# A change to a kernel

A Trainium2 kernel in raw Bass. Each change is traced through the code before it is run; then its result is given, and at the end why.

## The inputs

The reference program's inputs, by name, type and shape:

~~~text
x: float32 [1, 2048, 256]
ctx_1024: float32 [1, 1601, 256]
g_xattn: float32 [1]
g_ffn: float32 [1]
L0_xattn_Wq: float32 [256, 32]
L0_xattn_bq: float32 [32]
L0_xattn_Wk: float32 [256, 32]
L0_xattn_bk: float32 [32]
L0_xattn_Wv: float32 [256, 32]
L0_xattn_bv: float32 [32]
L0_xattn_Wo: float32 [32, 256]
L0_xattn_bo: float32 [256]
L0_ffn_router_w: float32 [256, 8]
L0_ffn_router_b: float32 [8]
L0_ffn_w1: float32 [8, 256, 1024]
L0_ffn_b1: float32 [8, 1024]
L0_ffn_w2: float32 [8, 1024, 256]
L0_ffn_b2: float32 [8, 256]
~~~

## The kernel

This version passes the check below. Parts that the changes do not touch are left out, as marked.

~~~python
from contextlib import ExitStack
import numpy as np
import concourse.bass as bass
from concourse import mybir
F32 = mybir.dt.float32
F32R = mybir.dt.float32r
BF16 = mybir.dt.bfloat16
F16 = mybir.dt.float16
I32 = mybir.dt.int32
U32 = mybir.dt.uint32
ALU = mybir.AluOpType
ACT = mybir.ActivationFunctionType
AX = mybir.AxisListType
P = 128
S = 2048
D = 256
KEYS = 1601
NH = 8
HD = 4
E = 8
TOPK = 512
FF = 1024
EPS = 1e-5
SCALE = 1.0 / np.sqrt(np.float32(D / NH))
QT = S // P
NC = 4
CT = QT // NC
CW = CT * P
NKT = -(-KEYS // P)
FULLKT = KEYS // P
KREST = KEYS - FULLKT * P
HG = 4
NG = NH // HG
KB = [(0, 512), (512, 512), (1024, 512), (1536, KREST)]
NKB = len(KB) * NG
MAXW = 401
MAXSTEP = 400
HALVES = CT * HG * 2
KROW_M = 24
BITS = 30
DIGIT = 3
WAYS = 1 << DIGIT
STEPS = BITS // DIGIT
TURNS = 2
BIG = 4096.0
KD = D // P
NF = FF // P
UP_BANKS = (3, 4)
NT = TOPK // P
C_ID, C_LOW, C_GRP = 0, 128, 256
C_MASK = 384
C_HEAD = 389
C_PT = 393
C_ONE = C_PT + 2 * QT
C_ALL = C_ONE + 128
C_IOTA = C_ALL
C_END = C_IOTA + TOPK
# ... lines 58 to 79 left out
def build(nc, x, ctxt, g_x, g_f, Wq, bq, Wk, bk, Wv, bv, Wo, bo, rw, rb, w1, b1, w2, b2, cf, cdigits, out, x2d):
# ... lines 81 to 88 left out
    with es:
        def sb(name, shape, dt=F32):
            return es.enter_context(nc.sbuf_tensor(name, shape, dt))
        def sem(name):
            return es.enter_context(nc.semaphore(name))
        cst = sb("cst", [P, C_END])
        digits = sb("digits", [P, STEPS, WAYS], I32)
        ident = cst[:, C_ID:C_ID + P]
# ... lines 97 to 101 left out
        gates = sb("gates", [P, 2])
        tg = sb("tg", [P, 2])
# ... lines 104 to 113 left out
        def ar(name, shape, dt=F32):
            return arena.enter_context(nc.sbuf_tensor(name, shape, dt))
        kpad = ar("kpad", [P, NH, KEYS], BF16)
        vp = ar("vp", [P, NKT, NG, HG, 32])
# ... lines 118 to 120 left out
        xn = ar("xn", [P, CT, D])
        xnT = ar("xnT", [P, KD, CW])
# ... lines 123 to 135 left out
        wv_sb = ar("wv_sb", [P, KD, 32])
        bias_sb = ar("bias_sb", [1, 3 * 32])
# ... lines 138 to 154 left out
        with nc.sbuf_tensor("ctx_sb", [P, NKT, D], F32) as ctx_sb, nc.sbuf_tensor("ctxT", [P, KD, KEYS], F32) as ctxT:
# ... lines 156 to 198 left out
        ps = es.enter_context(nc.psum_tensor("ps", [P, 8, 512], F32))
        PV, JOB = 6, 7
        job = ps[:, JOB, :]
        s_cst, s_wts, s_gate, s_rwts, s_b1, s_b2 = [sem(n) for n in ("consts_in", "weights_in", "gates_in", "router_in", "b1_in", "b2_in")]
        s_x = [sem(f"x_in{c}") for c in range(NC)]
        s_ctx = [sem(f"ctx_in{c}") for c in range(4)]
        s_zero, s_wrep, s_tg, s_bob, s_bf = [sem(n) for n in ("zeroed", "weights_spread", "tanh_done", "bo_scaled", "consts_cast")]
        s_biasp, s_bias = sem("bias_psum"), sem("bias_ready")
        s_ct, s_ctt = sem("ctx_transposed"), sem("ctx_taken")
        s_kp = sem("k_projected")
        s_v, s_vp = sem("v_projected"), sem("v_ready")
        s_st1, s_mv1, s_ve1, s_rs1, s_xn = [sem(n) for n in ("ln1_stats", "ln1_mean_var", "ln1_var_eps", "ln1_rstd", "ln1_out")]
        s_st2, s_mv2, s_ve2, s_rs2, s_x2 = [sem(n) for n in ("ln2_stats", "ln2_mean_var", "ln2_var_eps", "ln2_rstd", "ln2_out")]
        s_xb = sem("x_plus_bo")
        s_T, s_Tt, s_Q = sem("xn_transposed"), sem("xn_taken"), sem("q_projected")
        s_xf, s_c1, s_t1, s_c2, s_rows, s_kpad0, s_kpad1 = [sem(n) for n in (
            "qk_biased", "qk_high", "qk_rest", "qk_middle", "qk_rows", "k_padded_group0", "k_padded_group1")]
# ... lines 216 to 232 left out
        s_W2, s_bi, s_eo, s_put = sem("down_done"), sem("b2_added"), sem("expert_out"), sem("rows_added")
        block = es.enter_context(nc.Block())
        def kt_rows(kt):
            return P if kt < FULLKT else KREST
        def at_least(eng, s, n):
            if isinstance(n, int) and n <= 0:
                return
            eng.wait_ge(s, n)
        def apart(eng, s, n):
            at_least(eng, s, n)
            if not isinstance(n, int):
                eng.nop(nofuse=True)
        LEAD = 2
        def halves_of(kt, ahead):
            span = range(HALVES * (kt + LEAD) // NKT, HALVES * (kt + LEAD + 1) // NKT)
            return [(1 + n // HALVES, n % HALVES) for n in span if 1 + n // HALVES <= ahead]
        EARLY = HALVES * LEAD // NKT
        PLACE = NKT - LEAD
        J_OT, J_BACK, J_XN, J_WO, J_Q = 1, 2, (3, 4), (5, 7), (6, 8)
        J_X2, J_R, J_L = (3, 4), 6, 8
        FIRST_SPLITS = (3, 8, 13, 18, 23)
        BLOCKS = [("k", j, 0) for j in range(4)] + [("q", 0, 0)] + [("k", j, 1) for j in range(4)] + [("q", 0, 1)]
        ROWS_OF_UNIT = (BLOCKS.index(("q", 0, 0)) + 1, BLOCKS.index(("q", 0, 1)) + 1)
        @block.sync
        def _(sp):
            sp.sem_inc(s_x2st, 16)
            sp.dma_start(cst[:, :], cf).then_inc(s_cst, 16)
            for t, w in ((wk_sb, Wk), (wq_sb, Wq), (wv_sb, Wv)):
                sp.dma_start(t[:, :, :], w.rearrange("(k p) n -> p k n", p=P)).then_inc(s_wts, 16)
            for j, b in enumerate((bq, bk, bv)):
                sp.dma_start(bias_sb[0:1, 32 * j:32 * j + 32], b.rearrange("(o n) -> o n", o=1)).then_inc(s_wts, 16)
            for j in range(3):
                sp.dma_start(ctx_sb[:, 4 * j:4 * j + 4, :], ctx_v[:, 4 * j:4 * j + 4, :]).then_inc(s_ctx[j], 16)
                if j == 0:
                    sp.dma_start(xs[:, 0:CT, :], x_v[:, 0:CT, :]).then_inc(s_x[0], 16)
            sp.dma_start(ctx_sb[0:KREST, FULLKT, :], ctxt[0, FULLKT * P:KEYS, :]).then_inc(s_ctx[3], 16)
            for c in range(1, NC):
                sp.dma_start(xs[:, CT * c:CT * c + CT, :], x_v[:, CT * c:CT * c + CT, :]).then_inc(s_x[c], 16)
            for j, g in enumerate((g_x, g_f)):
                sp.dma_start(gates[:, j:j + 1], g.partition_broadcast(P)).then_inc(s_gate, 16)
            sp.dma_start(bob[:, :], bo.partition_broadcast(P)).then_inc(s_gate, 16)
            sp.dma_start(wo_sb[:, :], Wo).then_inc(s_rwts, 16)
            sp.dma_start(rw_sb[:, :, :], rw.rearrange("(k p) e -> p k e", p=P)).then_inc(s_rwts, 16)
            sp.dma_start(rb_sb[:, :], rb.rearrange("(e o) -> e o", o=1)).then_inc(s_rwts, 16)
            sp.dma_start(digits[:, :, :], cdigits).then_inc(s_rwts, 16)
            sp.dma_start(b1_sb[:, :], b1.rearrange("e (f p) -> (e f) p", p=P)).then_inc(s_b1, 16)
            sp.dma_start(b2b[:, :, :], b2.rearrange("e h -> (e h)").partition_broadcast(P)).then_inc(s_b2, 16)
            sp.dma_start(w1raw[:, :, :], w1_v[:, 0, :, :]).then_inc(s_w1in, 16)
            sp.dma_start(w2raw[:, :, :], w2_v[:, 0, :, :]).then_inc(s_w2in, 16)
            with sp.Fori(0, NC) as c:
                sp.wait_ge(s_x1, 2 * c + 2)
                sp.dma_start(out_v[:, bass.ts(c, CT), :], xs[:, bass.ts(c, CT), :]).then_inc(s_out1, 16)
                sp.wait_ge(s_x2, c + 1)
                sp.dma_start(x2_v[:, bass.ts(c, CT), :], x2[:, :, :]).then_inc(s_x2st, 16)
            with sp.Fori(1, E) as e:
                sp.wait_ge(s_w1h, e)
                sp.wait_ge(s_w1l, e)
                sp.dma_start(w1raw[:, :, :], w1_v[:, bass.ds(e, 1), :, :]).then_inc(s_w1in, 16)
                sp.wait_ge(s_w2h, 4 * e)
                sp.wait_ge(s_w2l, e)
                sp.dma_start(w2raw[:, :, :], w2_v[:, bass.ds(e, 1), :, :]).then_inc(s_w2in, 16)
            sp.wait_ge(s_out1, 16 * NC)
            sp.wait_ge(s_x2st, 16 * (NC + 1))
            sp.wait_ge(s_put, 16 * NT * E)
        @block.gpsimd
        def _(pool):
            nc.gpsimd.memset(mhalfp[:, :], -0.5)
            nc.gpsimd.memset(wqr[:, :, :, :], 0.0)
            nc.gpsimd.memset(wkr[:, :, :, :], 0.0)
            nc.gpsimd.memset(bqkr[:, :, :], 0.0).then_inc(s_zero, 1)
            nc.gpsimd.memset(mparts[:, :, :, :], 0.0).then_inc(s_zero, 1)
            nc.gpsimd.memset(vp[:, :, :, :, :], 0.0).then_inc(s_zero, 1)
            def rstd(c, mv, rs, s_mv, s_ve, s_rs):
                apart(pool, s_mv, c + 1)
                nc.gpsimd.tensor_scalar(rs[:, :], mv[:, :, 1], EPS, None, ALU.add).then_inc(s_ve, 1)
                apart(pool, s_ve, c + 1)
                nc.gpsimd.tensor_tensor(rs[:, :], rs[:, :], mhalfp[:, :], ALU.pow).then_inc(s_rs, 1)
            def add_bo(c):
                apart(pool, s_xn, c + 1)
                nc.gpsimd.tensor_tensor(xs[:, bass.ts(c, CT), :], xs[:, bass.ts(c, CT), :],
                                        bob[:, :].unsqueeze(1).to_broadcast([P, CT, D]), ALU.add).then_inc(s_xb, 1)
# ... lines 314 to 316 left out
            def chunk(i, last, first):
                if not last:
                    rstd(i + 1, mv1, rstd1, s_mv1, s_ve1, s_rs1)
                    add_bo(i + 1)
                if not first:
                    rstd(i - 1, mv2, rstd2, s_mv2, s_ve2, s_rs2)
            chunk(0, False, True)
            with pool.Fori(1, NC - 1) as i:
                chunk(i, False, False)
            chunk(NC - 1, True, False)
            rstd(NC - 1, mv2, rstd2, s_mv2, s_ve2, s_rs2)
            def w1_low(e):
                pool.wait_ge(s_w1h, e + 1)
                nc.gpsimd.tensor_tensor(w1l[:, :, :], w1raw[:, :, :], w1h[:, :, :].bitcast(F32), ALU.subtract).then_inc(s_w1l, 1)
            def w2_low(e):
                apart(pool, s_w2h, 4 * (e + 1))
                nc.gpsimd.tensor_tensor(w2l[:, :, :], w2raw[:, :, :], w2h[:, :, :].bitcast(F32), ALU.subtract).then_inc(s_w2l, 1)
            def gather(e):
                apart(pool, s_idx, e + 1)
                nc.gpsimd.tensor_copy(idx_get[:, :], idx_new[:, :]).then_inc(s_ig, 1)
                apart(pool, s_tr, KD * e)
                apart(pool, s_ig, e + 1)
                for t in range(NT):
                    nc.gpsimd.indirect_dma_start(
                        out=toks[:, t, :], out_offset=None, in_=x2d,
                        in_offset=bass.IndirectOffsetOnAxis(ap=idx_get[:, t:t + 1], axis=0)).then_inc(s_gat, 16)
            def keep_put(e):
                at_least(pool, s_put, 16 * NT * e)
                apart(pool, s_im, e + 1)
                nc.gpsimd.tensor_copy(idx_put[:, :], idx_mid[:, :]).then_inc(s_ip, 1)
                apart(pool, s_ip, e + 1)
            def keep_mid(e):
                apart(pool, s_gat, 16 * NT * (e + 1))
                nc.gpsimd.tensor_copy(idx_mid[:, :], idx_get[:, :]).then_inc(s_im, 1)
                apart(pool, s_im, e + 1)
            def scatter(e):
                for t in range(NT):
                    apart(pool, s_eo, NT * e + t + 1)
                    nc.gpsimd.indirect_dma_start(
                        out=out_rows, out_offset=bass.IndirectOffsetOnAxis(ap=idx_put[:, t:t + 1], axis=0),
                        in_=eo[:, t, :], in_offset=None, compute_op=ALU.add).then_inc(s_put, 16)
# ... lines 358 to 361 left out
            keep_mid(0)
            gather(1)
            pool.wait_ge(s_out1, 16 * NC)
            def expert(e, more, more2):
                if more:
                    w1_low(e + 1)
                keep_put(e)
                if more:
                    keep_mid(e + 1)
                if more2:
                    gather(e + 2)
                scatter(e)
                if more:
                    w2_low(e + 1)
            expert(0, True, True)
            with pool.Fori(1, E - 2) as e:
                expert(e, True, True)
            expert(E - 2, True, False)
            expert(E - 1, False, False)
        @block.scalar
        def _(act):
            act.wait_ge(s_gate, 48)
            nc.scalar.activation(tg[:, :], gates[:, :], ACT.Tanh).then_inc(s_tg, 1)
            def take(dst, src, s):
                return nc.scalar.activation(dst, src, ACT.Copy).then_inc(s, 1)
            def qk_bias(n, half, kind, g, w, bank, s_ready, cnt_ready):
                col = NG * (kind == "k") + g
                bias = biasqk[:, col:col + 1]
                act.wait_ge(s_ready, cnt_ready)
                at_least(act, s_t1, n)
                nc.scalar.activation(c1[:, 0:w], ps[:, bank, 0:w], ACT.Identity, bias=bias).then_inc(s_c1, 1)
                nc.scalar.activation(xf[:, half, 0:w], ps[:, bank, 0:w], ACT.Identity, bias=bias).then_inc(s_xf, 1)
            for j in range(4):
                for k in range(KD):
                    n = KD * j + k
                    act.wait_ge(s_ct, n + 1)
                    w = KB[j][1]
                    take(ctxT[:, k, 512 * j:512 * j + w], ps[:, n % 4, 0:w], s_ctt)
                if j == 1:
                    act.wait_ge(s_bias, 1)
                if j >= 1:
                    qk_bias(j - 1, (j - 1) % 2, "k", 0, KB[j - 1][1], 4 + (j - 1) % 2, s_kp, j)
            qk_bias(3, 1, "k", 0, KB[3][1], 5, s_kp, 4)
            for k in range(KD):
                act.wait_ge(s_T, k + 1)
                take(xnT[:, k, :], job, s_Tt)
            qk_bias(4, 0, "q", 0, CW, JOB, s_Q, 1)
            def pad_k1(j):
                lo, w = KB[j]
                act.wait_ge(s_rows, 5 + j + 1)
                for hh in range(HG):
                    last = nc.scalar.activation(kpad[:, HG + hh, lo:lo + w], krows[:, 0:w], ACT.Copy,
                                                scale=cst[:, C_HEAD + hh:C_HEAD + hh + 1])
                last.then_inc(s_kpad1, 1)
            for j in range(4):
                qk_bias(5 + j, (5 + j) % 2, "k", 1, KB[j][1], j % 2, s_kp, 4 + j + 1)
                if j >= 1:
                    pad_k1(j - 1)
            qk_bias(9, 1, "q", 1, CW, JOB, s_Q, 2)
            pad_k1(3)
            def exps(c, g, kt, i0):
                w = kt_rows(kt)
                step = NKT * (2 * c + g) + kt
                par = (NKT * g + kt) % 2
                for hh in range(HG):
                    act.wait_ge(s_sc, HG * step + hh + 1)
                    if hh == 0:
                        at_least(act, s_pv, step - 1)
                    nc.scalar.activation(probs[0:w, par, hh, :], ps[0:w, hh % 2, :], ACT.Exp,
                                         scale=float(SCALE)).then_inc(s_ex, 1)
            def take_o(u, g):
                act.wait_ge(s_pv, NKT * (u + 1))
                take(osb[:, g, :], ps[:, PV, :], s_o)
            def take_N(c, bank=JOB):
                act.wait_ge(s_N, c + 1)
                take(onT[:, :], ps[0:NH * HD, bank, :], s_Nt)
            def take_X(c, k, bank=JOB):
                act.wait_ge(s_X, KD * c + k + 1)
                take(x2T[:, k, :], ps[:, bank, :], s_Xt)
            def take_R(c):
                act.wait_ge(s_R, c + 1)
                nc.scalar.activation(lgT[:, :], ps[0:E, JOB, :], ACT.Identity, bias=rb_sb[:, :]).then_inc(s_lgT, 1)
            def chunk(i, first, last):
                for g in range(NG):
                    for kt in range(NKT):
                        exps(i, g, kt, i)
                        if kt == 0 and not (first and g == 0):
                            take_o(2 * i + g - 1, (g - 1) % 2)
                        if g == 0 and not first and kt == J_BACK:
                            take_N(i - 1)
                        if g == 0 and not last:
                            if kt in J_XN:
                                k = J_XN.index(kt)
                                act.wait_ge(s_T, KD * (i + 1) + k + 1)
                                take(xnT[:, k, :], job, s_Tt)
                            if kt in J_Q:
                                k = J_Q.index(kt)
                                n = NKB + NG * (i + 1) + k
                                qk_bias(n, k, "q", k, CW, JOB, s_Q, NG * (i + 1) + k + 1)
                        if g == 1 and not first:
                            if kt in J_X2:
                                take_X(i - 1, J_X2.index(kt))
                            if kt == J_R:
                                take_R(i - 1)
            chunk(0, True, False)
            with act.Fori(1, NC - 1) as i:
                chunk(i, False, False)
            chunk(NC - 1, False, True)
            take_o(2 * NC - 1, 1)
            def w1_high(e):
                act.wait_ge(s_w1in, 16 * (e + 1))
                take(w1h[:, :, :], w1raw[:, :, :], s_w1h)
            def w2_high(e, piece):
                act.wait_ge(s_w2in, 16 * (e + 1))
                a = 2 * piece
                take(w2h[:, a:a + 2, :], w2raw[:, a:a + 2, :], s_w2h)
            take_N(NC - 1, 2)
            for k in range(KD):
                take_X(NC - 1, k, k)
            take_R(NC - 1)
            act.wait_ge(s_rd, 1)
            nc.scalar.activation(rex[:, :, :], rex[:, :, :], ACT.Exp).then_inc(s_re, 1)
            w1_high(0)
            for piece in range(4):
                w2_high(0, piece)
            def rows_high(e):
                for k in range(KD):
                    act.wait_ge(s_tr, KD * e + k + 1)
                    take(tokh[:, k, :], ps[:, 1 + k, :], s_th)
            rows_high(0)
            def expert(e, more):
                for f in range(NF):
                    n = NF * e + f
                    bank = UP_BANKS[f % 2]
                    act.wait_ge(s_W1, n + 1)
                    at_least(act, s_hl, n - 1)
                    bias = b1T[:, bass.ds(n, 1)]
                    nc.scalar.activation(h1h[:, f, :], ps[:, bank, :], ACT.Relu, bias=bias).then_inc(s_hh, 1)
                    nc.scalar.activation(hf[:, f % 2, :], ps[:, bank, :], ACT.Relu, bias=bias).then_inc(s_hf, 1)
                    if 1 <= f <= 4 and not (isinstance(e, int) and e == 0):
                        w2_high(e, f - 1)
                if more:
                    w1_high(e + 1)
                    rows_high(e + 1)
                for t in range(NT):
                    n = NT * e + t
                    act.wait_ge(s_bi, n + 1)
                    if t == 0:
                        at_least(act, s_put, 16 * NT * e)
                    nc.scalar.activation(eo[:, t, :], biased[:, t % 2, :], ACT.Copy,
                                         scale=gall[:, bass.ds(e, 1), t]).then_inc(s_eo, 1)
# ... lines 513 to 517 left out
        def _(dve):
            chain = [0]
            def link(ins):
                chain[0] += 1
                ins.then_inc(s_dve, 1)
                dve.wait_ge(s_dve, chain[0])
            dve.wait_ge(s_cst, 16)
            dve.wait_ge(s_zero, 1)
            dve.wait_ge(s_wts, 96)
            for w, r in ((wk_sb, wkr), (wq_sb, wqr)):
# ... lines 528 to 540 left out
            nc.vector.tensor_scalar(biasqk[:, NG:2 * NG], job[:, NG:2 * NG], cst[:, C_MASK + 4:C_MASK + 5], None,
                                    ALU.add).then_inc(s_bias, 1)
            def ln_stats(c, src, st, mv, s_st, s_mv):
                for t in range(CT):
                    last = nc.vector.bn_stats(st[:, t, :], src(t))
                last.then_inc(s_st, 1)
                apart(dve, s_st, c + 1)
                for t in range(CT):
                    last = nc.vector.bn_aggr(mv[:, t, :], st[:, t, :])
                last.then_inc(s_mv, 1)
            def ln_apply(c, src, dst, mv, rs, s_rs, s_done):
                dve.wait_ge(s_rs, c + 1)
                for t in range(CT):
                    last = nc.vector.tensor_scalar(dst[:, t, :], src(t), mv[:, t, 0:1], rs[:, t:t + 1], ALU.subtract, ALU.mult)
                last.then_inc(s_done, 1)
            def xs_tile(c):
                return lambda t: xs[:, bass.ds(CT * c + t, 1), :]
            def ln1_stats(c):
                ln_stats(c, xs_tile(c), stats1, mv1, s_st1, s_mv1)
            def ln1_apply(c):
                at_least(dve, s_T, KD * c)
                ln_apply(c, xs_tile(c), xn, mv1, rstd1, s_rs1, s_xn)
            def ln2_stats(c):
                apart(dve, s_x1, 2 * c + 2)
                ln_stats(c, xs_tile(c), stats2, mv2, s_st2, s_mv2)
            def ln2_apply(c):
                dve.wait_ge(s_x2st, 16 * (c + 1))
                ln_apply(c, xs_tile(c), x2, mv2, rstd2, s_rs2, s_x2)
            def split(n, half, w, mask, dst):
                dve.wait_ge(s_c1, n + 1)
                dve.wait_ge(s_xf, n + 1)
                nc.vector.scalar_tensor_tensor(t1[:, 0:w], c1[:, 0:w], cst[:, C_MASK + mask:C_MASK + mask + 1], xf[:, half, 0:w],
                                               ALU.mult, ALU.add).then_inc(s_t1, 1)
                dve.wait_ge(s_t1, n + 1)
                nc.vector.tensor_copy(c2[:, 0:w], t1[:, 0:w]).then_inc(s_c2, 1)
                dve.wait_ge(s_c2, n + 1)
                nc.vector.scalar_tensor_tensor(dst, c2[:, 0:w], cst[:, C_MASK + mask + 1:C_MASK + mask + 2], t1[:, 0:w],
                                               ALU.mult, ALU.add).then_inc(s_rows, 1)
            dve.wait_ge(s_x[0], 16)
            ln1_stats(0)
            ln1_apply(0)
            for j in range(4):
# ... lines 583 to 585 left out
                for hh in range(HG):
                    last = nc.vector.tensor_scalar(kpad[:, hh, lo:lo + w], krows[:, 0:w],
                                                   cst[:, C_HEAD + hh:C_HEAD + hh + 1], None, ALU.mult)
                last.then_inc(s_kpad0, 1)
            split(4, 0, CW, 0, qrows[:, 0, 0:CW])
            def max_half(u, j):
                dve.wait_ge(s_mm, HALVES * u + j + 1)
                b = 2 + 2 * (j % 2)
                nc.vector.tensor_reduce(mhalf[:, j:j + 1], ps[:, b:b + 2, 0:MAXW], AX.XY, ALU.max).then_inc(s_mr, 1)
            def max_parts(u):
                dve.wait_ge(s_mr, HALVES * (u + 1))
                nc.vector.tensor_reduce(nmax[:, :], mhalf[:, :].rearrange("p (n h) -> p n h", h=2), AX.X, ALU.max,
                                        negate=True).then_inc(s_nm, 1)
                dve.wait_ge(s_nm, u + 1)
                at_least(dve, s_mpl, u)
                nm = nmax[:, :].rearrange("p (t h) -> p t h", h=HG)
                nc.vector.tensor_copy(mparts[:, :, :, KROW_M], nm).then_inc(s_mhi, 1)
                dve.wait_ge(s_mhi, u + 1)
                nc.vector.tensor_tensor(mparts[:, :, :, KROW_M + 1], nm, mparts[:, :, :, KROW_M], ALU.subtract).then_inc(s_mp, 1)
            def q_full(u, c, g):
                dve.wait_ge(s_mpl, u + 1)
                at_least(dve, s_sc, HG * NKT * (u - 1))
                nc.vector.tensor_tensor(qfull[:, g, :], job, qrows[:, g, bass.ts(c, CW)], ALU.add).then_inc(s_qf, 1)
            def normalise(u, c, g):
                sums = job.rearrange("p (t h r) -> p t h r", t=CT, h=HG)
                dve.wait_ge(s_S, u + 1)
                nc.vector.reciprocal(rec[:, :, :], sums[:, :, :, HD]).then_inc(s_rec, 1)
                if g == 0:
                    at_least(dve, s_N, c)
                dve.wait_ge(s_rec, u + 1)
                nc.vector.tensor_tensor(on[:, :, g, :, :], sums[:, :, :, 0:HD],
                                        rec[:, :, :].unsqueeze(3).to_broadcast([P, CT, HG, HD]), ALU.mult).then_inc(s_on, 1)
            def residual(c, j, bank=JOB):
                dve.wait_ge(s_W, 2 * c + j + 1)
                dve.wait_ge(s_xb, c + 1)
                rows = xs[:, bass.ds(CT * c + 2 * j, 2), :]
                nc.vector.scalar_tensor_tensor(rows, ps[:, bank, :].rearrange("p (t d) -> p t d", t=2), tg[:, 0:1], rows,
                                               ALU.mult, ALU.add).then_inc(s_x1, 1)
            def take_L(c, bank=JOB):
                dve.wait_ge(s_L, c + 1)
                nc.vector.tensor_copy(lg[:, bass.ts(c, CT), :], ps[:, bank, 0:CT * E].rearrange("p (t e) -> p t e", e=E)).then_inc(s_lg, 1)
            dve.wait_ge(s_zero, 2)
            for j in range(HALVES):
                max_half(0, j)
                if j == 1:
                    nc.vector.tensor_copy(ident_bf[:, :], ident)
                    nc.vector.tensor_copy(low_bf[:, :], cst[:, C_LOW:C_LOW + P])
                    nc.vector.tensor_copy(grp_bf[:, :], cst[:, C_GRP:C_GRP + P])
                    nc.vector.tensor_copy(ones_bf[:, :], cst[:, C_ONE:C_ONE + P])
                    nc.vector.tensor_copy(iota_h[:, :], cst[:, C_IOTA:C_IOTA + TOPK]).then_inc(s_bf, 1)
                if j in FIRST_SPLITS:
                    b = FIRST_SPLITS.index(j)
                    if b < 4:
                        at_least(dve, s_kpad1, b)
                        split(5 + b, (5 + b) % 2, KB[b][1], 2, krows[:, 0:KB[b][1]])
                    else:
                        split(9, 1, CW, 0, qrows[:, 1, 0:CW])
                if j == 12:
                    dve.wait_ge(s_v, 1)
                    dve.wait_ge(s_zero, 3)
                    nc.vector.tensor_copy(vp[:, 0:FULLKT, :, :, 0:HD].rearrange("p k g h d -> p k (g h) d"),
                                          ps[:, PV, 0:32 * FULLKT].rearrange("p (k h d) -> p k h d", h=NH, d=HD))
                    nc.vector.tensor_copy(vp[0:KREST, FULLKT, :, :, 0:HD].rearrange("p g h d -> p (g h) d"),
                                          ps[0:KREST, PV, 32 * FULLKT:32 * NKT].rearrange("p (h d) -> p h d", d=HD))
                    nc.vector.memset(vp[:, :, :, :, HD:HD + 1].rearrange("p k g h d -> p (k g h) d"), 1.0).then_inc(s_vp, 1)
                if j == 20:
                    dve.wait_ge(s_tg, 1)
                    nc.vector.tensor_scalar(bob[:, :], bob[:, :], tg[:, 0:1], None, ALU.mult).then_inc(s_bob, 1)
            max_parts(0)
            q_full(0, 0, 0)
            for j in range(EARLY):
                max_half(1, j)
            def chunk(i, first, last):
                for g in range(NG):
                    u = 2 * i + g
                    ahead = (1 - g) if last else 2
                    for kt in range(NKT):
                        if kt == PLACE + 1 and ahead:
                            q_full(u + 1, i + g, (g + 1) % 2)
                        for du, j in halves_of(kt, ahead):
                            if (du, j) == (1, HALVES - 1):
                                max_half(u + 1, j)
                                max_parts(u + 1)
                            else:
                                max_half(u + du, j)
                        if kt == J_OT and not (first and g == 0):
                            normalise(u - 1, i + g - 1, (g - 1) % 2)
                        if g == 0 and not last:
                            if kt == 0:
                                if first:
                                    for c in range(1, NC):
                                        dve.wait_ge(s_x[c], 16)
                                ln1_stats(i + 1)
                            if kt == 2:
                                ln1_apply(i + 1)
                            if kt in J_Q:
                                k = J_Q.index(kt)
                                split(NKB + NG * (i + 1) + k, k, CW, 0, qrows[:, k, bass.ts(i + 1, CW)])
                        if g == 0 and not first:
                            if kt in J_WO:
                                residual(i - 1, J_WO.index(kt))
                            if kt == 9:
                                ln2_stats(i - 1)
                            if kt == 11:
                                ln2_apply(i - 1)
                        if g == 1 and not first and kt == J_L:
                            take_L(i - 1)
            chunk(0, True, False)
            with dve.Fori(1, NC - 1) as i:
                chunk(i, False, False)
            chunk(NC - 1, False, True)
            c = NC - 1
            normalise(2 * NC - 1, c, 1)
# ... lines 699 to 713 left out
            nc.vector.memset(onesw[:, :], 1.0)
            nc.vector.tensor_copy(dat[:, :, :, 0:2], cst[:, C_PT:C_PT + 2 * QT].rearrange("p (t j) -> p t j", j=2)
                                  .unsqueeze(1).to_broadcast([P, E, QT, 2]))
            dve.wait_ge(s_re, 1)
# ... lines 718 to 741 left out
            chain[0] = base + 3 * STEPS
            nc.vector.tensor_scalar(dthr[:, :], ident, thr[:, :].bitcast(F32), None, ALU.mult).then_inc(s_dthr, 1)
            dve.wait_ge(s_thrb, 1)
            sc_flat = score[:, :, :].rearrange("p e t -> p (e t)")
# ... lines 746 to 768 left out
            def onehots(e, ts):
                for t in ts:
                    if t == 0:
                        at_least(dve, s_sl, e)
                    ins = nc.vector.tensor_scalar(onehot[:, t, :], iota_h[:, :], pos[:, bass.ds(QT * e + t, 1)], None, ALU.is_equal)
                    if t == QT - 1:
                        ins.then_inc(s_oh, 1)
            s_slot = s_dve
            ch = chain[0]
            def slots(e):
                dve.wait_ge(s_sl, e + 1)
                nc.vector.tensor_copy(slot[:, :, :], ps[:, 0, 0:5 * NT].rearrange("p (t j) -> p t j", j=5)).then_inc(s_slt, 1)
                dve.wait_ge(s_slt, e + 1)
                at_least(dve, s_ig, e)
                nc.vector.scalar_tensor_tensor(idx_new[:, :], slot[:, :, 0], float(QT), slot[:, :, 1], ALU.mult, ALU.add).then_inc(s_idx, 1)
                nc.vector.tensor_tensor(gsum[:, :], slot[:, :, 2], slot[:, :, 3], ALU.add).then_inc(s_dve, 1)
                dve.wait_ge(s_dve, ch + 2 * e + 1)
                nc.vector.tensor_tensor(gsum[:, :], gsum[:, :], slot[:, :, 4], ALU.add).then_inc(s_dve, 1)
                dve.wait_ge(s_dve, ch + 2 * e + 2)
                nc.vector.tensor_scalar(gall[:, bass.ds(e, 1), :], gsum[:, :].unsqueeze(1), tg[:, 1:2], None, ALU.mult)
            def rows_low(e):
                for k in range(KD):
                    dve.wait_ge(s_th, KD * e + k + 1)
                    nc.vector.tensor_tensor(tokl[:, k, :], ps[:, 1 + k, :], tokh[:, k, :].bitcast(F32), ALU.subtract).then_inc(s_tl, 1)
# ... lines 793 to 798 left out
            def expert(e, more, more2):
                for f in range(NF):
                    n = NF * e + f
                    dve.wait_ge(s_hf, n + 1)
                    nc.vector.tensor_tensor(h1l[:, f, :], hf[:, f % 2, :], h1h[:, f, :].bitcast(F32), ALU.subtract).then_inc(s_hl, 1)
                    if more2:
                        onehots(e + 2, range(3 * f, min(3 * f + 3, QT)))
                if more2:
                    slots(e + 2)
                if more:
                    rows_low(e + 1)
                for t in range(NT):
                    n = NT * e + t
                    dve.wait_ge(s_W2, n + 1)
                    at_least(dve, s_eo, n - 1)
                    nc.vector.tensor_tensor(biased[:, t % 2, :].unsqueeze(1), ps[:, 5 + t % 2, 0:D].unsqueeze(1),
                                            b2b[:, bass.ds(e, 1), :], ALU.add).then_inc(s_bi, 1)
            expert(0, True, True)
            with dve.Fori(1, E - 2) as e:
                expert(e, True, True)
            expert(E - 2, True, False)
            expert(E - 1, False, False)
        @block.tensor
        def _(pe):
            mm = nc.tensor.matmul
            pe.wait_ge(s_wrep, 1)
            for j in range(2 * NG):
                last = mm(job[:, j:j + 1], bqkr[:, j, :], cst[0:1, C_ONE:C_ONE + 1], start=True, stop=True)
            last.then_inc(s_biasp, 1)
            def k_project(j, g):
                lo, w = KB[j]
                n = 5 * g + j
                pe.wait_ge(s_ctt, KD * (4 if g else j + 1))
                at_least(pe, s_xf, 5 * g + j - 1 if j >= 2 else 0)
                for k in range(KD):
                    last = mm(ps[:, (0 if g else 4) + j % 2, 0:w], wkr[:, k, g, :], ctxT[:, k, lo:lo + w], start=(k == 0), stop=(k == KD - 1))
                last.then_inc(s_kp, 1)
            def transpose_xn(c, k):
                pe.wait_ge(s_xn, c + 1)
                for t in range(CT):
                    last = nc.tensor.transpose(job[:, P * t:P * t + P], xn[:, t, P * k:P * k + P], ident)
                last.then_inc(s_T, 1)
            def q_project(c, g):
                pe.wait_ge(s_Tt, KD * (c + 1))
                for k in range(KD):
                    last = mm(job, wqr[:, k, g, :], xnT[:, k, :], start=(k == 0), stop=(k == KD - 1))
                last.then_inc(s_Q, 1)
            for j in range(4):
                for k in range(KD):
                    n = KD * j + k
                    pe.wait_ge(s_ctx[j], 16)
                    at_least(pe, s_ctt, n - 3)
                    for t in range(4 if j < 3 else 1):
                        w = kt_rows(4 * j + t)
                        last = nc.tensor.transpose(ps[:, n % 4, P * t:P * t + w], ctx_sb[0:w, 4 * j + t, P * k:P * k + P],
                                                   cst[0:w, C_ID:C_ID + w])
                    last.then_inc(s_ct, 1)
                if j >= 1:
                    k_project(j - 1, 0)
            k_project(3, 0)
            pe.wait_ge(s_bias, 1)
            for k in range(KD):
                at_least(pe, s_Tt, k)
                transpose_xn(0, k)
            q_project(0, 0)
            def project_v():
                for kt in range(NKT):
                    w = kt_rows(kt)
                    o = ps[0:w, PV, 32 * kt:32 * kt + 32]
                    for k in range(KD):
                        mm(o, ctxT[:, k, P * kt:P * kt + w], wv_sb[:, k, :], start=(k == 0), stop=False)
                    last = mm(o, cst[0:1, C_ONE:C_ONE + w], bias_sb[0:1, 64:96], start=False, stop=True)
                last.then_inc(s_v, 1)
            def max_scores(u, c, g, j):
                t, hh, half = j // (2 * HG), (j // 2) % HG, j % 2
                if j == 0:
                    pe.wait_ge(s_rows, ROWS_OF_UNIT[u] if isinstance(u, int) and u < 2 else NKB + u + 1)
                at_least(pe, s_mr, HALVES * u + j - 1)
                q = qrows[:, g, bass.ds(CW * c + P * t, P)]
                for b in range(2):
                    lo = MAXSTEP * (2 * half + b)
                    last = mm(ps[:, 2 + 2 * (j % 2) + b, 0:MAXW], q, kpad[:, HG * g + hh, lo:lo + MAXW], start=True, stop=True)
                last.then_inc(s_mm, 1)
            def place_max(u):
                pe.wait_ge(s_mp, u + 1)
                for t in range(CT):
                    last = mm(job[:, P * t:P * t + P], mparts[:, t, :, :].rearrange("p h r -> p (h r)"), ident_bf[:, :], start=True, stop=True)
                last.then_inc(s_mpl, 1)
            def pv(step, c, g, kt):
                w = kt_rows(kt)
                par = (NKT * g + kt) % 2
                pe.wait_ge(s_ex, HG * (step + 1))
                if kt == 0:
                    at_least(pe, s_o, 2 * c + g)
                for hh in range(HG):
                    last = mm(ps[32 * hh:32 * hh + 32, PV, :], vp[0:w, kt, g, hh, :], probs[0:w, par, hh, :],
                              start=(kt == 0), stop=(kt == NKT - 1))
                last.then_inc(s_pv, 1)
            def transpose_o(u, g):
                pe.wait_ge(s_o, u + 1)
                for t in range(CT):
                    last = nc.tensor.transpose(job[:, P * t:P * t + P], osb[:, g, P * t:P * t + P], ident)
                last.then_inc(s_S, 1)
            def transpose_back(c, bank=JOB):
                apart(pe, s_on, 2 * c + 2)
                for t in range(CT):
                    last = nc.tensor.transpose(ps[0:NH * HD, bank, P * t:P * t + P],
                                               on[:, t, :, :, :].rearrange("p g h d -> p (g h d)"), ident)
                last.then_inc(s_N, 1)
            def wo(c, j, bank=JOB):
                pe.wait_ge(s_Nt, c + 1)
                for t in range(2):
                    a = P * (2 * j + t)
                    last = mm(ps[:, bank, D * t:D * t + D], onT[:, a:a + P], wo_sb[:, :], start=True, stop=True)
                last.then_inc(s_W, 1)
            def transpose_x2(c, k, bank=JOB):
                pe.wait_ge(s_x2, c + 1)
                for t in range(CT):
                    last = nc.tensor.transpose(ps[:, bank, P * t:P * t + P], x2[:, t, P * k:P * k + P], ident)
                last.then_inc(s_X, 1)
            def router(c):
                pe.wait_ge(s_Xt, KD * (c + 1))
                for k in range(KD):
                    last = mm(job[0:E, :], rw_sb[:, k, :], x2T[:, k, :], start=(k == 0), stop=(k == KD - 1))
                last.then_inc(s_R, 1)
            def transpose_logits(c, bank=JOB):
                apart(pe, s_lgT, c + 1)
                for t in range(CT):
                    last = nc.tensor.transpose(ps[:, bank, E * t:E * t + E], lgT[:, P * t:P * t + P], cst[0:E, C_ID:C_ID + E])
                last.then_inc(s_L, 1)
            for j in range(HALVES):
                if j < 2:
                    pe.wait_ge(s_kpad0, 2 * j + 2)
                    pe.wait_ge(s_xf, 2 * j + 2)
                max_scores(0, 0, 0, j)
                if j == 1:
                    k_project(0, 1)
                if j == 2:
                    k_project(1, 1)
                if j == 5:
                    project_v()
                if j == 10:
                    k_project(2, 1)
                if j == 15:
                    k_project(3, 1)
                if j == 17:
                    pe.wait_ge(s_xf, 5)
                    q_project(0, 1)
            pe.wait_ge(s_vp, 1)
            pe.wait_ge(s_bf, 1)
            pe.wait_ge(s_rwts, 64)
            pe.wait_ge(s_xf, len(BLOCKS))
            place_max(0)
            pe.wait_ge(s_kpad1, 4)
            for j in range(EARLY):
                max_scores(1, 0, 1, j)
            def chunk(i, first, last_):
                owner = [(s_qf, 2 * i + 1)]
                def short(fn, reader, *a):
                    at_least(pe, *owner[0])
                    fn(*a)
                    owner[0] = reader
                for g in range(NG):
                    u = 2 * i + g
                    def half(du, j):
                        max_scores(u + du, i + (g + du) // 2, (g + du) % 2, j)
                    pe.wait_ge(s_qf, u + 1)
                    for kt in range(NKT):
                        w = kt_rows(kt)
                        step = NKT * u + kt
                        halves = halves_of(kt, (1 - g) if last_ else 2)
                        for hh in range(HG):
                            at_least(pe, s_ex, HG * step + hh - 1)
                            mm(ps[0:w, hh % 2, :], kpad[:, HG * g + hh, P * kt:P * kt + w], qfull[:, g, :],
                               start=True, stop=True).then_inc(s_sc, 1)
                            if hh == 1 and not (first and g == 0 and kt == 0):
                                if kt == 0:
                                    pv(step - 1, i + g - 1, (g - 1) % 2, NKT - 1)
                                else:
                                    pv(step - 1, i, g, kt - 1)
                            elif halves and hh != 3:
                                half(*halves.pop(0))
                        for du, j in halves:
                            half(du, j)
                        if kt == J_OT and not (first and g == 0):
                            short(transpose_o, (s_on, u), u - 1, (g - 1) % 2)
                        if g == 0 and not first:
                            if kt == J_BACK:
                                short(transpose_back, (s_Nt, i), i - 1)
                            if kt in J_WO:
                                k = J_WO.index(kt)
                                short(wo, (s_x1, 2 * (i - 1) + k + 1), i - 1, k)
                        if g == 0 and not last_:
                            if kt in J_XN:
                                k = J_XN.index(kt)
                                short(transpose_xn, (s_Tt, KD * (i + 1) + k + 1), i + 1, k)
                            if kt in J_Q:
                                k = J_Q.index(kt)
                                short(q_project, (s_xf, NKB + NG * (i + 1) + k + 1), i + 1, k)
                        if g == 1 and not first:
                            if kt in J_X2:
                                k = J_X2.index(kt)
                                short(transpose_x2, (s_Xt, KD * (i - 1) + k + 1), i - 1, k)
                            if kt == J_R:
                                short(router, (s_lgT, i), i - 1)
                            if kt == J_L:
                                short(transpose_logits, (s_lg, i), i - 1)
                        if kt == PLACE and not (last_ and g == 1):
                            short(place_max, (s_qf, u + 2), u + 1)
                return owner[0]
            chunk(0, True, False)
            with pe.Fori(1, NC - 1) as i:
                chunk(i, False, False)
            owner = chunk(NC - 1, False, True)
            c = NC - 1
            pv(NKT * 2 * NC - 1, c, 1, NKT - 1)
            pe.wait_ge(s_b1, 16)
            nc.tensor.transpose(ps[:, 5, 0:E * NF], b1_sb[:, :], cst[0:E * NF, C_ID:C_ID + E * NF]).then_inc(s_b1p, 1)
            pe.wait_ge(*owner)
            transpose_o(2 * NC - 1, 1)
# ... lines 1019 to 1025 left out
            pe.wait_ge(s_score, 1)
            nc.tensor.transpose(ps[:, 0, 0:P], score[:, :, :].rearrange("p e t -> p (e t)"), ident).then_inc(s_sct, 1)
            with pe.Fori(0, TURNS) as turn:
                for j in range(STEPS // TURNS):
                    pe.wait_ge(s_cnt, STEPS // TURNS * turn + j + 1)
                    mm(ps[:, 1, 0:WAYS], grp_bf[:, :], cnt[:, :], start=True, stop=True).then_inc(s_tot, 1)
            pe.wait_ge(s_dthr, 1)
            mm(ps[:, 2, 0:P], cst[:, C_ONE:C_ONE + P], dthr[:, :], start=True, stop=True).then_inc(s_thrb, 1)
            pe.wait_ge(s_gteq, 1)
            mm(ps[:, 3, 0:256], low_bf[:, :], gteq[:, :, :].rearrange("p j n -> p (j n)"), start=True, stop=True)
            mm(ps[:, 4, 0:P], ones_bf[:, :], gteq[:, 0, :], start=True, stop=True).then_inc(s_rank, 1)
            pe.wait_ge(s_pos, 1)
            def fill_slots(e):
                pe.wait_ge(s_oh, e + 1)
                at_least(pe, s_slt, e)
                for s in range(NT):
                    for t in range(QT):
                        last = mm(ps[:, 0, 5 * s:5 * s + 5], onehot[:, t, P * s:P * s + P],
                                  dat[:, bass.ds(e, 1), t, :], start=(t == 0), stop=(t == QT - 1))
                last.then_inc(s_sl, 1)
            def transpose_rows(e):
                pe.wait_ge(s_gat, 16 * NT * (e + 1))
                at_least(pe, s_tl, KD * e)
                for k in range(KD):
                    for t in range(NT):
                        last = nc.tensor.transpose(ps[:, 1 + k, P * t:P * t + P], toks[:, t, P * k:P * k + P], ident)
                    last.then_inc(s_tr, 1)
# ... lines 1053 to 1055 left out
            def expert(e, more, more2):
                pe.wait_ge(s_w1h, e + 1)
                pe.wait_ge(s_w1l, e + 1)
                pe.wait_ge(s_th, KD * (e + 1))
                pe.wait_ge(s_tl, KD * (e + 1))
                for f in range(NF):
                    at_least(pe, s_hf, NF * e + f - 1)
                    terms = [(w, r, k) for k in range(KD) for w, r in ((w1h, tokh), (w1h, tokl), (w1l, tokh))]
                    for n, (w, r, k) in enumerate(terms):
                        last = mm(ps[:, UP_BANKS[f % 2], :], w[:, k, P * f:P * f + P], r[:, k, :], start=(n == 0), stop=(n == len(terms) - 1))
                    last.then_inc(s_W1, 1)
                if more:
                    transpose_rows(e + 1)
                if more2:
                    fill_slots(e + 2)
                pe.wait_ge(s_w2h, 4 * (e + 1))
                pe.wait_ge(s_w2l, e + 1)
                for t in range(NT):
                    at_least(pe, s_bi, NT * e + t - 1)
                    for f in range(NF):
                        if t == 0:
                            pe.wait_ge(s_hl, NF * e + f + 1)
                        for n, (h, w) in enumerate(((h1h, w2h), (h1h, w2l), (h1l, w2h))):
                            last = mm(ps[:, 5 + t % 2, 0:D], h[:, f, P * t:P * t + P], w[:, f, :],
                                      start=(f == 0 and n == 0), stop=(f == NF - 1 and n == 2))
                    last.then_inc(s_W2, 1)
# ... lines 1082 to 1086 left out
INS = ["x", "ctx_1024", "g_xattn", "g_ffn", "L0_xattn_Wq", "L0_xattn_bq", "L0_xattn_Wk", "L0_xattn_bk", "L0_xattn_Wv",
       "L0_xattn_bv", "L0_xattn_Wo", "L0_xattn_bo", "L0_ffn_router_w", "L0_ffn_router_b", "L0_ffn_w1", "L0_ffn_b1",
       "L0_ffn_w2", "L0_ffn_b2"]
def kernel(**inputs):
# ... lines 1091 to 1095 left out
    args = [nc.dram_tensor(n, a.shape, mybir.dt.from_np(a.dtype), kind="ExternalInput").ap() for n, a in arrays.items()]
    out = nc.dram_tensor("out", (1, S, D), F32, kind="ExternalOutput").ap()
    x2d = nc.dram_tensor("x2_rows", (S, D), F32, kind="Internal").ap()
# ... lines 1099 to 1102 left out
~~~

## The check

Each version is built for the chip and then run in the instruction-level simulator with its race detector on. The run must end, and the outputs must be finite and agree with the reference within bounds. A version can fail by a data race, a semaphore race, a deadlock, NaN or inf, wrong values, a read of memory that it has not written, or a refusal by the build. The simulator fills memory that was never written with NaN and refuses most reads of bytes that still belong to an earlier tile. The race detector takes semaphore waits and drains, with what follows from them, as order. Queue order serves between TensorE's matmuls and transposes, except in the row-tile case below; on another engine it does not order a compute instruction's write after an earlier compute instruction's read, whatever the distance. It also counts as data races, when nothing orders them, two engines on one PSUM bank and 32-partition quadrant, reads included; two matmuls from different row tiles of one tiling mode into one bank and quadrant; and two Pool instructions in which different Q7 cores both read or both write the same 16 partitions, the cores being counted from each operand's start partition. A wait on an engine's compute instruction covers its earlier compute instructions. Most reads of SBUF or PSUM bytes last written under another tensor's name are refused, padding included.

## Change 1, to the kernel above

~~~diff
--- before.py
+++ after.py
@@ -251,6 +251,7 @@
         J_OT, J_BACK, J_XN, J_WO, J_Q = 1, 2, (3, 4), (5, 7), (6, 8)
         J_X2, J_R, J_L = (3, 4), 6, 8
         FIRST_SPLITS = (3, 8, 13, 18, 23)
+        FIRST_VALUES = range(6, 32, 2)
         BLOCKS = [("k", j, 0) for j in range(4)] + [("q", 0, 0)] + [("k", j, 1) for j in range(4)] + [("q", 0, 1)]
         ROWS_OF_UNIT = (BLOCKS.index(("q", 0, 0)) + 1, BLOCKS.index(("q", 0, 1)) + 1)
         @block.sync
@@ -380,8 +381,6 @@
             expert(E - 1, False, False)
         @block.scalar
         def _(act):
-            act.wait_ge(s_gate, 48)
-            nc.scalar.activation(tg[:, :], gates[:, :], ACT.Tanh).then_inc(s_tg, 1)
             def take(dst, src, s):
                 return nc.scalar.activation(dst, src, ACT.Copy).then_inc(s, 1)
             def qk_bias(n, half, kind, g, w, bank, s_ready, cnt_ready):
@@ -398,14 +397,16 @@
                     w = KB[j][1]
                     take(ctxT[:, k, 512 * j:512 * j + w], ps[:, n % 4, 0:w], s_ctt)
                 if j == 1:
+                    for k in range(KD):
+                        act.wait_ge(s_T, k + 1)
+                        take(xnT[:, k, :], ps[:, (JOB, PV)[k], :], s_Tt)
                     act.wait_ge(s_bias, 1)
                 if j >= 1:
                     qk_bias(j - 1, (j - 1) % 2, "k", 0, KB[j - 1][1], 4 + (j - 1) % 2, s_kp, j)
             qk_bias(3, 1, "k", 0, KB[3][1], 5, s_kp, 4)
-            for k in range(KD):
-                act.wait_ge(s_T, k + 1)
-                take(xnT[:, k, :], job, s_Tt)
             qk_bias(4, 0, "q", 0, CW, JOB, s_Q, 1)
+            act.wait_ge(s_gate, 48)
+            nc.scalar.activation(tg[:, :], gates[:, :], ACT.Tanh).then_inc(s_tg, 1)
             def pad_k1(j):
                 lo, w = KB[j]
                 act.wait_ge(s_rows, 5 + j + 1)
@@ -640,19 +641,18 @@
                         split(5 + b, (5 + b) % 2, KB[b][1], 2, krows[:, 0:KB[b][1]])
                     else:
                         split(9, 1, CW, 0, qrows[:, 1, 0:CW])
-                if j == 12:
-                    dve.wait_ge(s_v, 1)
-                    dve.wait_ge(s_zero, 3)
-                    nc.vector.tensor_copy(vp[:, 0:FULLKT, :, :, 0:HD].rearrange("p k g h d -> p k (g h) d"),
-                                          ps[:, PV, 0:32 * FULLKT].rearrange("p (k h d) -> p k h d", h=NH, d=HD))
-                    nc.vector.tensor_copy(vp[0:KREST, FULLKT, :, :, 0:HD].rearrange("p g h d -> p (g h) d"),
-                                          ps[0:KREST, PV, 32 * FULLKT:32 * NKT].rearrange("p (h d) -> p h d", d=HD))
-                    nc.vector.memset(vp[:, :, :, :, HD:HD + 1].rearrange("p k g h d -> p (k g h) d"), 1.0).then_inc(s_vp, 1)
                 if j == 20:
                     dve.wait_ge(s_tg, 1)
                     nc.vector.tensor_scalar(bob[:, :], bob[:, :], tg[:, 0:1], None, ALU.mult).then_inc(s_bob, 1)
             max_parts(0)
             q_full(0, 0, 0)
+            dve.wait_ge(s_v, NKT)
+            dve.wait_ge(s_zero, 3)
+            nc.vector.tensor_copy(vp[:, 0:FULLKT, :, :, 0:HD].rearrange("p k g h d -> p k (g h) d"),
+                                  ps[:, PV, 0:32 * FULLKT].rearrange("p (k h d) -> p k h d", h=NH, d=HD))
+            nc.vector.tensor_copy(vp[0:KREST, FULLKT, :, :, 0:HD].rearrange("p g h d -> p (g h) d"),
+                                  ps[0:KREST, PV, 32 * FULLKT:32 * NKT].rearrange("p (h d) -> p h d", d=HD))
+            nc.vector.memset(vp[:, :, :, :, HD:HD + 1].rearrange("p k g h d -> p (k g h) d"), 1.0).then_inc(s_vp, 1)
             for j in range(EARLY):
                 max_half(1, j)
             def chunk(i, first, last):
@@ -833,10 +833,10 @@
                 for k in range(KD):
                     last = mm(ps[:, (0 if g else 4) + j % 2, 0:w], wkr[:, k, g, :], ctxT[:, k, lo:lo + w], start=(k == 0), stop=(k == KD - 1))
                 last.then_inc(s_kp, 1)
-            def transpose_xn(c, k):
+            def transpose_xn(c, k, bank=JOB):
                 pe.wait_ge(s_xn, c + 1)
                 for t in range(CT):
-                    last = nc.tensor.transpose(job[:, P * t:P * t + P], xn[:, t, P * k:P * k + P], ident)
+                    last = nc.tensor.transpose(ps[:, bank, P * t:P * t + P], xn[:, t, P * k:P * k + P], ident)
                 last.then_inc(s_T, 1)
             def q_project(c, g):
                 pe.wait_ge(s_Tt, KD * (c + 1))
@@ -853,22 +853,21 @@
                         last = nc.tensor.transpose(ps[:, n % 4, P * t:P * t + w], ctx_sb[0:w, 4 * j + t, P * k:P * k + P],
                                                    cst[0:w, C_ID:C_ID + w])
                     last.then_inc(s_ct, 1)
+                if j == 1:
+                    pe.wait_ge(s_bias, 1)
+                    transpose_xn(0, 0)
+                    transpose_xn(0, 1, PV)
                 if j >= 1:
                     k_project(j - 1, 0)
+                if j == 2:
+                    q_project(0, 0)
             k_project(3, 0)
-            pe.wait_ge(s_bias, 1)
-            for k in range(KD):
-                at_least(pe, s_Tt, k)
-                transpose_xn(0, k)
-            q_project(0, 0)
-            def project_v():
-                for kt in range(NKT):
-                    w = kt_rows(kt)
-                    o = ps[0:w, PV, 32 * kt:32 * kt + 32]
-                    for k in range(KD):
-                        mm(o, ctxT[:, k, P * kt:P * kt + w], wv_sb[:, k, :], start=(k == 0), stop=False)
-                    last = mm(o, cst[0:1, C_ONE:C_ONE + w], bias_sb[0:1, 64:96], start=False, stop=True)
-                last.then_inc(s_v, 1)
+            def project_v(kt):
+                w = kt_rows(kt)
+                o = ps[0:w, PV, 32 * kt:32 * kt + 32]
+                for k in range(KD):
+                    mm(o, ctxT[:, k, P * kt:P * kt + w], wv_sb[:, k, :], start=(k == 0), stop=False)
+                mm(o, cst[0:1, C_ONE:C_ONE + w], bias_sb[0:1, 64:96], start=False, stop=True).then_inc(s_v, 1)
             def max_scores(u, c, g, j):
                 t, hh, half = j // (2 * HG), (j // 2) % HG, j % 2
                 if j == 0:
@@ -935,8 +934,8 @@
                     k_project(0, 1)
                 if j == 2:
                     k_project(1, 1)
-                if j == 5:
-                    project_v()
+                if j in FIRST_VALUES:
+                    project_v(FIRST_VALUES.index(j))
                 if j == 10:
                     k_project(2, 1)
                 if j == 15:
~~~

### Trace

1. The diff in order, without judgement.
   - `FIRST_VALUES = range(6, 32, 2)` is new.
   - ACT: the `s_gate` wait and the Tanh into `tg` (`s_tg`) move from the head to after `qk_bias(4, ...)`.
   - ACT: the two takes into `xnT` move inside `j == 1` and read banks `(JOB, PV)[k]`, which are 7 and 6 (`s_T`, `s_Tt`).
   - DVE: the block that fills `vp` from bank 6 leaves `j == 12`. It now stands after `q_full(0, 0, 0)` and waits `s_v >= NKT`; it still increments `s_vp`.
   - PE: `transpose_xn` gains `bank`. Both chunk-0 transposes move into `j == 1`, and `q_project(0, 0)` into `j == 2`.
   - PE: `project_v` takes one `kt`, increments `s_v` each time, and is called at each j in `FIRST_VALUES` instead of once at j = 5.

2. `FIRST_VALUES`. `HALVES = CT * HG * 2` = 4·4·2 = 32, so j runs 0 to 31. The range gives 6, 8, ..., 30, which is 13 entries. `NKT` is ceil(1601/128) = 13. Index 0 falls at j = 6, index 6 at j = 18 and index 12 at j = 30. Every tile is projected once, `s_v` ends at 13, and `dve.wait_ge(s_v, NKT)` asks for 13. The counts agree.

3. Tanh moved. Who needs `tg` early? The printed readers are the `bob` scaling at DVE j = 20 behind `dve.wait_ge(s_tg, 1)`, `residual` and the `gall` multiply, both later on DVE. ACT reaches the Tanh after `qk_bias(4)`, which waits `s_Q >= 1` and `s_t1 >= 4`. Neither needs `s_tg`. The read of `bob` is still behind the gate DMAs, because Tanh follows `act.wait_ge(s_gate, 48)`. Lines 314 to 316, on Pool before the first chunk, are left out, so their waits are not judged.

4. xn transposes, PE side. Can they meet an old reader of bank 7? The bias columns in `job` are read by DVE, and `pe.wait_ge(s_bias, 1)` precedes both transposes. Bank 6 has no earlier printed user. `transpose_xn` waits `s_xn >= 1`, which comes from `ln1_apply(0)`. On DVE that sits after the bias work and needs `s_x[0]` and `s_rs1`, none of which depends on a later PE instruction in the printed lines.

5. First-phase interlock between ACT and PE.
   - PE order is ct 0 to 3, T1, T2, `k_project(0,0)` (needs `s_ctt` 2), ct 4 and 5 (need `s_ctt` 1 and 2), `k_project(1,0)` (needs 4), `q_project` (needs `s_Tt` 2), ct 6 and 7 (need 3 and 4), `k_project(2,0)` (needs `s_ctt` 6 and `s_xf` 1), `k_project(3,0)` (needs 8 and `s_xf` 2).
   - ACT order is takes 0 to 3, the xn takes, `qk_bias(0)`, takes 4 and 5, `qk_bias(1)`, takes 6 and 7, `qk_bias(2)`, `qk_bias(3)`, `qk_bias(4)`.
   - Each ACT wait on PE is on a PE instruction earlier than any PE wait on ACT's later work. No cycle appears here.

6. Bank 7 between `q_project(0, 0)` and ACT's read in `qk_bias(4)`. Does PE write it meanwhile? The next writer is `q_project(0, 1)` at j = 17, behind `pe.wait_ge(s_xf, 5)`. The fifth `xf` increment is issued after `c1` in `qk_bias(4)`, so both reads are covered. That closes.

7. Bank 6 reuse. ACT reads it in the second xn take. `project_v(0)` at j = 6 writes it after `q_project(0, 0)`, which waited `s_Tt >= 2`. The 13 groups now have score matmuls between them, but those write banks 2 to 5 and the k projections banks 0 and 1. Each group in bank 6 is complete before the next `start=True`. By the Trainium skill's page on PSUM such a start clears bits and not data, so finished columns survive.

8. DVE's moved block. The order on DVE after the 32 halves is now:
   - `max_parts(0)`, which ends with an `s_mp` increment to 1;
   - `q_full(0, 0, 0)`, beginning with `dve.wait_ge(s_mpl, u + 1)`, so `s_mpl >= 1`;
   - the wait on `s_v`, the copies and the memset `.then_inc(s_vp, 1)`.

   Who raises `s_mpl` to 1? Only `place_max`, by `last.then_inc(s_mpl, 1)`. Its first call on PE stands after the halves loop:
   `pe.wait_ge(s_vp, 1)`, `pe.wait_ge(s_bf, 1)`, `pe.wait_ge(s_rwts, 64)`, `pe.wait_ge(s_xf, len(BLOCKS))`, `place_max(0)`.

   The diff has no hunk there, so `s_vp >= 1` is still demanded before `place_max(0)`. The only printed increment of `s_vp` is the DVE memset, now behind `q_full(0, 0, 0)`.

   In values: PE finishes j = 31 with `s_v` = 13 and stops on `s_vp` = 0. DVE finishes `max_parts(0)` with `s_mp` = 1 and stops on `s_mpl` = 0. Each needs an instruction the other has not reached. In the old order the memset at j = 12 came before `max_parts(0)`, so `s_vp` was 1 in time.

9. Can another engine break the cycle? ACT, once past `pad_k1(3)`, enters `exps` and waits `s_sc >= 1`, from a PE matmul after `place_max(0)`. Pool's `rstd(1, ...)` needs `s_mv1` at 2, which DVE gives only inside its chunk. SP waits for `s_x1`. None increments `s_vp` or `s_mpl`. The cycle is independent of timing.

10. Does something fail earlier? Do both engines reach that point? The halves loop on PE waits `s_mr >= j - 1`, which DVE supplies. `k_project(2, 1)` and `k_project(3, 1)` need `s_xf` 6 and 7, from `qk_bias` calls on ACT after the Tanh, which needs only input DMAs. `project_v` reads `ctxT` up to j = 30; the allocations in lines 156 to 198 are left out, but no printed write before j = 31 is new to this window. No race appears in the printed lines before the stall.

11. Weighing. The transposes, the bank 6 reuse and the split of `project_v` all close. The DVE/PE wait cycle, `q_full(0)` on `s_mpl` against `place_max(0)` behind `s_vp`, is certain on every schedule and is met before the first attention step. The forecast is a hang.

Verdict before the run: it deadlocks (chance of passing: 2 in 100).

### Result

The version deadlocked.

~~~text
DeadlockException: Deadlock detected!
simulate(): machine quiescent with 17 timeline(s) still parked — deadlock:
  core 0 I-142: parked on SemWait { wait: SyncWait { sync_type: semaphore, id: 127, ant_name: Some("ln1_mean_var"), wait_mode: sem_ge_imm, wait_value: Some(2), wait_reg: None }, receive_overhead_ns: 35 }
  core 0 I-2067: parked on SemWait { wait: SyncWait { sync_type: semaphore, id: 152, ant_name: Some("max_placed"), wait_mode: sem_ge_imm, wait_value: Some(1), wait_reg: None }, receive_overhead_ns: 7 }
  core 0 I-3706: parked on SemWait { wait: SyncWait { sync_type: semaphore, id: 125, ant_name: Some("v_ready"), wait_mode: sem_ge_imm, wait_value: Some(1), wait_reg: None }, receive_overhead_ns: 12 }
  core 0 I-489: parked on SemWait { wait: SyncWait { sync_type: semaphore, id: 154, ant_name: Some("scores"), wait_mode: sem_ge_imm, wait_value: Some(1), wait_reg: None }, receive_overhead_ns: 8 }
[cut]
~~~

## Trying a fix

Step 8 found this fault. The message's "max_placed" wait for 1 is DVE in q_full(0, 0, 0), and "v_ready" for 1 is PE before place_max(0). "scores" at 1 (ACT) and "ln1_mean_var" at 2 (Pool) are step 9's followers.

~~~diff
--- before.py
+++ after.py
@@ -944,9 +944,9 @@
                     pe.wait_ge(s_xf, 5)
                     q_project(0, 1)
-            pe.wait_ge(s_vp, 1)
             pe.wait_ge(s_bf, 1)
             pe.wait_ge(s_rwts, 64)
             pe.wait_ge(s_xf, len(BLOCKS))
             place_max(0)
+            pe.wait_ge(s_vp, 1)
             pe.wait_ge(s_kpad1, 4)
             for j in range(EARLY):
~~~

place_max(0) uses bank 7, mparts and ident_bf, covered by s_xf, s_mp and s_bf. It can raise s_mpl, so DVE reaches the vp block, whose s_v count of 13 is complete. The moved s_vp wait still precedes every pv, guarding vp and bank 6. The remaining risk is a hidden second fault, such as a left-out allocation over ctxT, now read until j = 30; no printed line suggests one. Chance of passing: 90 in 100.

The patched version passed the check.

The passing run confirms that the wait cycle was the fault and that no second fault stops the check, though the patched version was not run on a chip. The patch cures the fault: the moved wait still guards `vp` and bank 6 before the first `pv`. The EARLY `max_scores` calls still stand behind `s_vp`, as they did before; by the printed code the wait could also stand after that loop, ahead of `chunk(0, True, False)`.

## Why change 1 failed

The deciding rule comes from the code: when each of two waits can be met only by an increment that lies behind the other, no schedule ends the stall. The memset at `j == 12`, ahead of `max_parts(0)` and `q_full(0, 0, 0)`, kept the lines safe before the change. The Trainium skill's page on debugging hangs names unsatisfiable semaphore waits as a cause, so a chip would hang too.

The trace in hindsight. The forecast was right, by the real cause. Step 8 decided it, and step 9 showed that no other engine could break the cycle; both hold. Steps 3 and 10 touched left-out lines and said so. The stall settles that the halves loops complete. The patched version, which keeps the moved transposes, the split `project_v` and the late Tanh, settles for the simulator what steps 3 and 4 left to lines not printed, and the doubt of step 10 about `ctxT` being read up to j = 30.

To carry over. When a block that raises a semaphore is moved later on one engine, list the waits it now stands behind, and check that the engine raising those does not first wait on the moved semaphore, directly or through another engine.
